# A change to a kernel

A Trainium2 kernel in Tile for eight cores. Each change is traced through the code before it is run; then its result is given, and at the end why.

## The inputs

From the reference program:

~~~python
kernel_name = 'mk_seq_preln_d1_jaxref_r8_572a75'
~~~

The reference program's inputs, by name, type and shape, before any split over the cores:

~~~text
L0_attn_x: bfloat16 [8, 1024, 128]
L0_attn_Wq: bfloat16 [1024, 128]
L0_attn_Wk: bfloat16 [1024, 128]
L0_attn_Wv: bfloat16 [1024, 128]
L0_attn_Wg: bfloat16 [8, 128]
L0_attn_bg: bfloat16 [8]
L0_attn_Wdl: bfloat16 [96, 128]
L0_attn_Lparam: bfloat16 [8, 12]
L0_attn_Wo: bfloat16 [128, 1024]
L0_attn_ln_g: bfloat16 [128]
L0_attn_ln_b: bfloat16 [128]
L0_ffn_Wg: bfloat16 [128, 8]
L0_ffn_bg: bfloat16 [8]
L0_ffn_We: bfloat16 [8, 128, 128]
L0_ffn_be: bfloat16 [8, 128]
~~~

## The kernel

This version passes the check below.

~~~python
import contextlib
import ml_dtypes
import numpy as np
import concourse.bass as bass
import concourse.tile as tile
from concourse import mybir
BF = mybir.dt.bfloat16
F32 = mybir.dt.float32
I32 = mybir.dt.int32
AF = mybir.ActivationFunctionType
OP = mybir.AluOpType
NB, H, D = 8, 8, 128
EPS = 1e-5
SKIP_LOG = -32.0
NEG = -30000.0
PAD = 112
TW = 136
FC, FW = 1024, 1024
def input_shard_spec():
    return {"L0_attn_x": (("core_a", "core_b", "hbm"), None, None)}
def _level(d):
    return np.minimum(np.where(d <= 0, 0, np.floor(np.log2(np.maximum(d, 1))).astype(int) + 1), 10)
def _toeplitz(c, w, levels, limit=None):
    t = np.zeros((128, w), np.float32)
    v = np.arange(w)
    for tau in range(8):
        d = tau + c - v
        lv = _level(d)
        for r, l in enumerate(levels):
            t[tau * 12 + r] = (lv == l) & (d >= 0)
        t[tau * 12 + 8] = d < 0 if limit is None else d <= limit + tau
        t[tau * 12 + 9 : tau * 12 + 12] = 1.0
    return t
def _consts():
    bf = ml_dtypes.bfloat16
    ident = np.eye(128, dtype=np.float32)
    cmat = ident - 1.0 / 128.0
    sel = np.zeros((128, 16), np.float32)
    gn = np.zeros((128, 8, 16), np.float32)
    for k in range(3):
        for h in range(8):
            sel[72 + k * 8 + h, h] = 1.0
            sel[72 + k * 8 + h, 8 + h] = -1.0
            gn[72 + k * 8 + h, h] = -1.0
    cb = np.concatenate([ident, cmat, sel, gn.reshape(128, 128), _toeplitz(120, TW, list(range(8)))], axis=1).astype(bf)
    rc = np.zeros((32, 8, 8, 64), np.float32)
    for k in range(3):
        for h in range(8):
            rc[k * 8 + h, :, h, :] = -1.0
    far = np.stack([_toeplitz(FC, FW, [7, 8, 9, 10], 112 + 8 * g2) for g2 in range(2)], axis=1).astype(bf)
    i = np.arange(128)
    tri = np.concatenate([-(i[:, None] <= i[None, :]).astype(np.float32), -np.ones((128, 128), np.float32)], axis=1)
    return cb, tri, rc.reshape(32, -1).astype(bf), far
def kernel(tc, ins, outs):
    nc = tc.nc
    V, S, P, TE, SY = nc.vector, nc.scalar, nc.gpsimd, nc.tensor, nc.sync
    cb_np, tri_np, rc_np, far_np = _consts()
    cb_d = nc.inline_tensor(cb_np, name="cst_bf")
    tri_d = nc.inline_tensor(tri_np, name="cst_tri")
    rc_d = nc.inline_tensor(rc_np, name="cst_rows")
    far_d = nc.inline_tensor(far_np, name="cst_far")
    g = {k[3:]: v[tuple(slice(None) for _ in v.shape)] for k, v in ins.items()}
    out = outs[0][:, :, :]
    with contextlib.ExitStack() as ctx:
        cp = ctx.enter_context(tc.sbuf_pool(name="cp", bufs=1))
        wk = ctx.enter_context(tc.sbuf_pool(name="wk", bufs=4))
        sm = ctx.enter_context(tc.sbuf_pool(name="sm", bufs=3))
        ps = ctx.enter_context(tc.psum_pool(name="ps", bufs=1))
        BUFS = {"u": 2, "s": 1, "z": 1, "p": 1, "t": 3}
        def pt(tag, shape, dt=F32):
            return ps.tile(shape, dt, tag=tag, bufs=BUFS[tag], name=tag)
        S.preload_act_table_set("natural_log_exp_and_others")
        xr = cp.tile([128, NB, D], BF, name="xr")
        xv = g["attn_x"].rearrange("o (n p) d -> p (o n) d", p=128)
        cb = cp.tile([128, 400 + TW], BF, name="cb")
        wgd = cp.tile([104, D], BF, name="wgd")
        brow = cp.tile([128, 104], BF, name="brow")
        wq = cp.tile([128, H, D], BF, tag="wq", name="wq")
        wkk = cp.tile([128, H, D], BF, tag="wkk", name="wkk")
        wv = cp.tile([128, H, D], BF, name="wv")
        wo = cp.tile([128, H, D], BF, tag="wo", name="wo")
        we = cp.tile([128, 8, D], BF, name="we")
        tri = cp.tile([128, 256], F32, name="tri")
        R = [cp.tile([128, 8, H, 64], BF, name=f"R{q}") for q in range(2)]
        ident, cmat = cb[:, 0:128], cb[:, 128:256]
        sel, nsel = cb[:, 256:264], cb[:, 264:272]
        gn = cb[:, 272:400]
        toe = [cb[:, 408:536], cb[:, 400:528]]
        ones = cp.tile([128, 128], BF, name="ones")
        C = cp.tile([128, NB, 16, H], BF, name="C")
        xTp = cp.tile([128, PAD + NB * D], BF, name="xTp")
        CT = cp.tile([128, PAD + NB * D], BF, name="CT")
        xn = cp.tile([128, NB, D], BF, name="xn")
        xsA = cp.tile([128, 7, NB, D], BF, name="xsA")
        xsh = [xsA[:, c] for c in range(7)] + [xn[:]]
        onef = cp.tile([8, 1], F32, name="onef")
        L = [cp.tile([128, 4, 2, 128], BF, name=f"L{i}") for i in range(4)]
        lng = cp.tile([128, D], BF, name="lng")
        lnb = cp.tile([128, D], BF, name="lnb")
        wgf = cp.tile([128, 8], BF, name="wgf")
        bgf = cp.tile([128, 8], BF, name="bgf")
        be = cp.tile([128, D], BF, name="be")
        gts = [cp.tile([128, 2, 128], BF, name=f"gt{i}") for i in range(3)]
        def fill(i):
            src = CT[96:120, 64 * i : 64 * i + 176]
            P.tensor_copy(L[i % 4][96:120], bass.AP(src.tensor, src.offset, [src.ap[0], [16, 4], [0, 2], [1, 128]]))
        st = cp.tile([128, NB, 6], F32, name="st")
        mv = cp.tile([128, NB, 2], F32, name="mv")
        rs = cp.tile([128, NB], F32, name="rs")
        wgT = cp.tile([128, 104], BF, name="wgT")
        zg = cp.tile([128, NB, 8], F32, name="zg")
        sg = cp.tile([128, NB, 8], F32, name="sg")
        M = cp.tile([128, H, D], BF, name="M")
        def stats(lo, hi):
            for n in range(lo, hi):
                V.bn_stats(out=st[:, n, :], in_=xr[:, n, :])
        def aggr(lo, hi):
            for n in range(lo, hi):
                V.bn_aggr(out=mv[:, n, :], in_=st[:, n, :])
        def rstd(q):
            sl = slice(4 * q, 4 * q + 4)
            S.activation(rs[:, sl], mv[:, sl, 1], AF.Ln, bias=EPS)
            S.activation(rs[:, sl], rs[:, sl], AF.Exp, scale=-0.5)
        def norm(lo, hi):
            for n in range(lo, hi):
                V.tensor_scalar(xn[:, n, :], xr[:, n, :], mv[:, n, 0:1], rs[:, n : n + 1], OP.subtract, OP.mult)
        def flip_mm(q):
            p = pt("sz"[q], [128, 4, D], BF)
            for n in range(4):
                TE.transpose(p[:, n, :], xn[:, 4 * q + n, :], ident)
            return p
        def flip_evac(q, p):
            V.tensor_copy(xTp[:, PAD + 512 * q : PAD + 512 * q + 512], p[:].rearrange("p n d -> p (n d)"))
        def flip(q):
            flip_evac(q, flip_mm(q))
        def zproj(q):
            p = zbias()
            zmain(q, p)
            return p
        def zbias():
            p = pt("u", [128, 4, 104])
            for n in range(4):
                TE.matmul(p[:, n, 0:8], ones[:], brow[:, 0:8], start=n == 0, stop=False, skip_group_check=True)
                TE.matmul(
                    p[:, n, 8:104], ones[:], brow[:, 8:104].rearrange("p (h l) -> p l h", h=H),
                    start=False, stop=False, skip_group_check=True,
                )
            return p
        def zmain(q, p):
            for n in range(4):
                TE.matmul(
                    p[:, n, :], xTp[:, PAD + 128 * (4 * q + n) : PAD + 128 * (4 * q + n + 1)], wgT[:],
                    start=False, stop=n == 3, skip_group_check=True,
                )
        def softplus_exp(q, p, zl, lo, hi, between=lambda k: None):
            sl = slice(4 * q, 4 * q + 4)
            S.activation(zg[:, sl], p[:, :, 0:8], AF.Abs)
            S.activation(zl[:], p[:, :, 8 + 8 * lo : 8 + 8 * hi], AF.Abs)
            between(0)
            S.activation(zg[:, sl], zg[:, sl], AF.Exp, scale=-1.0)
            between(1)
            S.activation(zl[:], zl[:], AF.Exp, scale=-1.0)
            S.activation(zg[:, sl], zg[:, sl], AF.Ln, bias=1.0)
            S.activation(zl[:], zl[:], AF.Ln, bias=1.0)
        def softplus_g(q, p):
            sl = slice(4 * q, 4 * q + 4)
            V.scalar_tensor_tensor(sg[:, sl], p[:, :, 0:8], 0.0, zg[:, sl], OP.max, OP.add)
        def softplus_l(q, p, zl, lo, hi):
            V.scalar_tensor_tensor(zl[:], p[:, :, 8 + 8 * lo : 8 + 8 * hi], 0.0, zl[:], OP.max, OP.add)
        def loglam(q, Cd, zl, n):
            sl = slice(4 * q, 4 * q + 4)
            S.activation(Cd[:, sl, 0:n, :].rearrange("p n l h -> p n (l h)"), zl[:], AF.Ln, bias=1e-18)
        ra = cp.tile([128, NB, H], F32, name="ra")
        pre = cp.tile([128, NB, H], F32, name="pre")
        def prefix(q):
            if q == 0:
                V.tensor_tensor(pre[:, 2], sg[:, 0], sg[:, 1], OP.add)
                V.tensor_copy(pre[:, 1], sg[:, 0])
            for n in (range(3, 5) if q == 0 else range(5, 8)):
                V.tensor_tensor(pre[:, n], pre[:, n - 1], sg[:, n - 1], OP.add)
        def cums(q):
            lo = max(4 * q, 1)
            pg = pt("t", [128, 4, H])
            TE.matmul(pg[:], tri[:, 0:128], sg[:, 4 * q : 4 * q + 4], start=True, stop=False, skip_group_check=True)
            TE.matmul(
                pg[:, lo - 4 * q : 4, :], tri[:, 128:256], pre[:, lo : 4 * q + 4], start=False, stop=True, skip_group_check=True
            )
            return pg
        def split(q, pg, between=lambda: None):
            sl = slice(4 * q, 4 * q + 4)
            def two(ap):
                return ap.unsqueeze(2).to_broadcast([128, 4, 2, H])
            V.tensor_copy(C[:, sl, 9:13:3, :], two(pg[:]))
            V.tensor_tensor(ra[:, sl], pg[:], C[:, sl, 9, :], OP.subtract)
            between()
            V.tensor_copy(C[:, sl, 10:14:3, :], two(ra[:, sl]))
            V.tensor_tensor(C[:, sl, 11, :], ra[:, sl], C[:, sl, 10, :], OP.subtract)
            V.tensor_tensor(C[:, sl, 14, :], ra[:, sl], C[:, sl, 10, :], OP.subtract)
        def crows(q, Csrc, CTpd):
            pc = pt("t", [128, 4, 128], BF)
            for n in range(4):
                TE.transpose(pc[:, n, :], Csrc[:, 4 * q + n].rearrange("p r h -> p (r h)"), ident)
            for e, lo in ((V.tensor_copy, 0), (S.copy, 2)):
                e(
                    CTpd[:, :, 16 * lo : 16 * lo + 32].rearrange("p t (n g) -> p n g t", n=2),
                    pc[0:96, lo : lo + 2].rearrange("p n (g t) -> p n g t", t=8),
                )
            return pc
        def scatter(CTpd, Rdst, engs):
            for tau in range(8):
                engs[tau].dma_start(out=Rdst[tau * 12 : (tau + 1) * 12, tau, :, :], in_=CTpd[:, tau, :])
        CTp = [cp.tile([96, 8, 64], BF, name=f"CTp{q}") for q in range(2)]
        def ct_evac(q, pc):
            S.copy(CT[:, PAD + 512 * q : PAD + 512 * q + 512], pc[:].rearrange("p n t -> p (n t)"))
        def mm_h(dst, lhs, rhs, q, tag, scale=None):
            p = pt(tag, [128, 4, 128])
            for h in range(4):
                TE.matmul(p[:, h, :], lhs[:, q * 4 + h, :], rhs(q * 4 + h), start=True, stop=True)
            return p, dst[:, q * 4 : q * 4 + 4, :]
        def qproj(tb, name="Qp", bufs=NB, tags="zz", engs="SS"):
            Qp = wk.tile([128, H, 128], BF, name=name, bufs=bufs)
            for q in range(2):
                p = pt(tags[q], [128, 4, 128])
                for h in range(4):
                    TE.matmul(
                        p[:, h, :], M[:, q * 4 + h, :], xTp[:, bass.ds(tb * 128 + PAD, 128)], start=True, stop=True
                    )
                if engs[q] == "S":
                    S.copy(Qp[:, q * 4 : q * 4 + 4, :], p[:])
                else:
                    V.tensor_copy(Qp[:, q * 4 : q * 4 + 4, :], p[:])
            return Qp
        woT = cp.tile([128, H, D], BF, name="woT")
        N_ = cp.tile([128, H, D], BF, name="N_")
        weR = cp.tile([128, 8, D], BF, tag="wo", name="weR")
        wgc = cp.tile([128, 8], BF, name="wgc")
        weT = cp.tile([128, 8, D], BF, name="weT")
        def wprep(k, tag="p"):
            if k < 2:
                p, d = mm_h(woT, wo, lambda h: cmat, k, tag)
                S.copy(d, p[:])
            elif k < 4:
                p, d = mm_h(N_, wv, lambda h: woT[:, h, :], k - 2, tag)
                (S.copy if k == 2 else V.tensor_copy)(d, p[:])
            else:
                p = pt("p", [128, 8, D], BF)
                for h in range(8):
                    TE.transpose(p[:, h, :], we[:, h, :], ident)
                V.tensor_copy(weR[:], p[:])
                p = pt("p", [128, 8])
                TE.matmul(p[:], cmat, wgf[:], start=True, stop=True)
                V.tensor_copy(wgc[:], p[:])
                for q in range(2):
                    p = pt("p", [128, 4, D])
                    TE.matmul(p[:], cmat, weR[:, 4 * q : 4 * q + 4, :], start=True, stop=True)
                    (V.tensor_copy if q else S.copy)(weT[:, 4 * q : 4 * q + 4, :], p[:])
        def win_u(i):
            Lt = L[i % 4]
            if 0 < i < 13:
                fill(i + 3)
            pw = pt("u", [128, 4, H, 16])
            for b in range(4):
                for g2 in range(2):
                    gi = (8 * i + 2 * b + g2) % 64
                    TE.matmul(
                        pw[:, b, :, 8 * g2 : 8 * g2 + 8], Lt[:, b, g2],
                        R[i // 8][:, :, :, gi].rearrange("p t h -> p h t"),
                        start=b + g2 == 0, stop=b + g2 == 4, skip_group_check=True,
                    )
            W = wk.tile([128, 4, H, 16], BF, name="W", bufs=3)
            S.activation(W[:], pw[:], AF.Exp)
            return W
        def win_s(i, W):
            pss = pt("s", [128, 4, H, 16])
            Qp = Qps[i // 2]
            for b in range(4):
                k = 16 * (4 * i + b)
                c = 64 * (i % 2) + 16 * b
                TE.matmul(
                    pss[:, b], xTp[:, k : k + 128], Qp[:, :, c : c + 16], start=b == 0, stop=b == 3, skip_group_check=True
                )
            A = wk.tile([128, 4, H, 16], BF, name="A", bufs=3)
            V.tensor_tensor(A[:], pss[:], W[:], OP.mult)
            return A
        def win_z(i, A, zs):
            pz = pt("z", [128, H, 64])
            for b in range(4):
                k = 4 * i + b
                TE.matmul(
                    pz[:, :, 16 * b : 16 * b + 16], xsh[k % 8][:, k // 8, :], A[:, b],
                    start=b == 0, stop=b == 3, skip_group_check=True,
                )
            S.copy(zs[:, :, 64 * (i % 2) : 64 * (i % 2) + 64], pz[:])
        ET = mybir.EngineType
        first = []
        with tc.manual_schedule(engines={ET.PE, ET.Activation, ET.DVE, ET.SP, ET.Pool}):
            SY.dma_start(out=xr[:, 0:4, :], in_=xv[:, 0:4, :])
            S.dma_start(out=wgd[8:104, :], in_=g["attn_Wdl"])
            SY.dma_start(out=wgd[0:8, :], in_=g["attn_Wg"])
            S.dma_start(out=cb[:], in_=cb_d[:, :])
            SY.dma_start(out=xr[:, 4:8, :], in_=xv[:, 4:8, :])
            S.dma_start(out=wkk[:], in_=g["attn_Wk"].rearrange("(h s) d -> s h d", s=128))
            SY.dma_start(out=wq[:], in_=g["attn_Wq"].rearrange("(h s) d -> s h d", s=128))
            SY.dma_start(out=tri[:], in_=tri_d[:, :])
            SY.dma_start(out=R[0][96:128].rearrange("p t h n -> p (t h n)"), in_=rc_d[:, :])
            SY.dma_start(out=wo[:], in_=g["attn_Wo"].rearrange("o (h d) -> o h d", h=H))
            SY.dma_start(out=wv[:], in_=g["attn_Wv"].rearrange("(h s) d -> s h d", s=128))
            V.memset(R[0][0:96], 0.0)
            P.memset(brow[:], 0.0)
            P.dma_start(out=brow[0:1, 0:8], in_=g["attn_bg"].unsqueeze(0))
            P.dma_start(out=brow[0:1, 8:104], in_=g["attn_Lparam"].rearrange("h l -> (h l)").unsqueeze(0))
            P.memset(ones[:], 1.0)
            P.memset(onef[:], 1.0)
            P.memset(C[:, :, 8, :], NEG)
            P.memset(C[:, :, 15, :], 0.0)
            P.memset(xTp[:, 0:PAD], 0.0)
            P.memset(CT[:, 0:PAD], 0.0)
            P.memset(xsA[:, :, 0, :], 0.0)
            P.memset(R[1][0:96], 0.0)
            SY.dma_start(out=R[1][96:128].rearrange("p t h n -> p (t h n)"), in_=rc_d[:, :])
            stats(0, 4)
            aggr(0, 4)
            rstd(0)
            pw_ = pt("t", [128, 104], BF)
            TE.transpose(pw_[:], wgd[:], ident[0:104, 0:104])
            S.copy(wgT[:, 0:8], pw_[:, 0:8])
            S.copy(
                wgT[:, 8:104].rearrange("p (l h) -> p l h", h=H), pw_[:, 8:104].rearrange("p (h l) -> p l h", h=H)
            )
            stats(4, 7)
            norm(0, 4)
            flip(0)
            p0 = zproj(0)
            stats(7, 8)
            aggr(4, 8)
            zl0 = cp.tile([128, 4, 64], F32, name="zl0")
            zl1 = cp.tile([128, 4, 64], F32, name="zl1")
            def rstd1(k):
                if k == 0:
                    S.activation(rs[:, 4:8], mv[:, 4:8, 1], AF.Ln, bias=EPS)
                else:
                    S.activation(rs[:, 4:8], rs[:, 4:8], AF.Exp, scale=-0.5)
            def base(i):
                for g2 in range(2):
                    V.tensor_copy(L[i][:, :, g2, :], toe[g2].unsqueeze(1).to_broadcast([128, 4, 128]))
            base(0)
            def warm(k):
                p = pt("t", [128, 512])
                for _ in range(k):
                    TE.matmul(p[:], ident, xn[:, 0:4], start=True, stop=True)
            softplus_exp(0, p0, zl0, 0, 8, rstd1)
            pm0, dm0 = mm_h(M, wq, lambda h: wkk[:, h, :], 0, "p")
            pm1, dm1 = mm_h(M, wq, lambda h: wkk[:, h, :], 1, "u")
            norm(4, 6)
            softplus_g(0, p0)
            prefix(0)
            pg0 = cums(0)
            norm(6, 8)
            softplus_l(0, p0, zl0, 0, 8)
            fp1 = flip_mm(1)
            p1 = zbias()
            warm(2)
            loglam(0, C, zl0, 8)
            S.mul(dm0, pm0[:], float(1.0 / np.sqrt(128.0)))
            S.mul(dm1, pm1[:], float(1.0 / np.sqrt(128.0)))
            def shift(c, e):
                dl = 16 * (7 - c)
                e.dma_start(out=xsh[c][dl:128, 0:NB], in_=xn[0 : 128 - dl, 0:NB])
                SY.dma_start(out=xsh[c][0:dl, 1:NB], in_=xn[128 - dl : 128, 0 : NB - 1])
            for c in range(4):
                shift(c, P)
            split(0, pg0, lambda: flip_evac(1, fp1))
            pc0 = crows(0, C, CTp[0])
            zmain(1, p1)
            scatter(CTp[0], R[0], [SY, P, SY, P, SY, P, SY, P])
            softplus_exp(1, p1, zl1, 0, 8)
            ct_evac(0, pc0)
            for c in range(4, 7):
                shift(c, SY)
            base(1)
            Qps = {0: qproj(0, tags="zp", engs="SV")}
            fill(0)
            fill(1)
            base(2)
            warm(4)
            softplus_g(1, p1)
            prefix(1)
            pg1 = cums(1)
            softplus_l(1, p1, zl1, 0, 8)
            base(3)
            fill(2)
            loglam(1, C, zl1, 8)
            wprep(0, "s")
            wprep(1, "p")
            warm(1)
            split(1, pg1)
            SY.dma_start(out=we[:], in_=g["ffn_We"].rearrange("e o i -> o e i"))
            SY.dma_start(out=lng[:], in_=g["attn_ln_g"].partition_broadcast(128))
            SY.dma_start(out=lnb[:], in_=g["attn_ln_b"].partition_broadcast(128))
            SY.dma_start(out=wgf[:], in_=g["ffn_Wg"])
            SY.dma_start(out=bgf[:], in_=g["ffn_bg"].partition_broadcast(128))
            pc1 = crows(1, C, CTp[1])
            ct_evac(1, pc1)
            scatter(CTp[1], R[1], [SY] * 8)
            fill(3)
            xres = cp.tile([128, NB, D], BF, name="xres")
            P.tensor_copy(xres[:], xn[:])
            xb = cp.tile([128, NB, D], F32, name="xb")
            W0 = win_u(0)
            A0 = win_s(0, W0)
            W1 = win_u(1)
            Qps[1] = qproj(1, tags="zp", engs="SV")
            A1 = win_s(1, W1)
            pf = pt("t", [8, 56])
            TE.matmul(pf[:], sel, CT[:, PAD + 128 : PAD + 1024 : 16], start=True, stop=False)
            TE.matmul(pf[:], nsel, CT[:, PAD + 15 : PAD + 911 : 16], start=False, stop=True)
            fl = sm.tile([8, 56], F32, name="fl")
            fc = sm.tile([8, 1], F32, name="fc")
            V.tensor_scalar(fl[:], pf[:], SKIP_LOG, 0.0, OP.is_gt, OP.add, accum_out=fc[:])
            pf2 = pt("t", [1, 1])
            TE.matmul(pf2[:], fc[:], onef[:], start=True, stop=True)
            fi = sm.tile([1, 1], I32, name="fi")
            V.tensor_copy(fi[:], pf2[:])
            first = [A0, A1]
        P.memset(be[:], 0.0)
        SY.dma_start(out=be[0:8, :], in_=g["ffn_be"])
        for t_ in gts:
            P.memset(t_[:], 0.0)
        outb = [cp.tile([128, D], BF, name=f"outb{k}") for k in range(NB)]
        PIECES = [(0, 1), (2, 3), (4, 5), (6,), (7,)]
        gath = [cp.tile([64, 8, 2, D], BF, name=f"gath{k}") for k in range(NB)]
        def far_path():
            far = cp.tile([128, 2, FW], BF, name="far")
            SY.dma_start(out=far[:], in_=far_d[:, :, :])
            R2 = cp.tile([128, 8, H, 128], BF, name="R2")
            V.memset(R2[:], 0.0)
            C2 = cp.tile([128, NB, 16, H], BF, name="C2")
            V.memset(C2[:], 0.0)
            zf_ = cp.tile([128, 4, 32], F32, name="zf_")
            CTp2 = cp.tile([96, 8, 64], BF, name="CTp2")
            V.tensor_copy(C2[:, :, 8:12, :], C[:, :, 8:12, :])
            for q in range(2):
                p = zproj(q)
                softplus_exp(q, p, zf_, 7, 11)
                softplus_l(q, p, zf_, 7, 11)
                loglam(q, C2, zf_, 4)
                crows(q, C2, CTp2)
                scatter(CTp2, R2[:, :, :, 64 * q : 64 * q + 64], [SY] * 8)
            xacc = cp.tile([128, NB, D], F32, name="xacc")
            P.tensor_copy(xacc[:], xn[:])
            with tc.For_i(1, NB, 1) as tb:
                Qf = qproj(tb, "Qf", 1)
                with tc.For_i(0, tb, 1) as kt:
                    dv = nc.s_assert_within((kt - tb) * 128 + FC, 128, 896)
                    zf = wk.tile([128, H, 128], BF, name="zf", bufs=1)
                    for hf in range(2):
                        pw = pt("u", [128, 4, H, 16])
                        for gg in range(8):
                            TE.matmul(
                                pw[:, gg // 2, :, 8 * (gg % 2) : 8 * (gg % 2) + 8],
                                far[:, gg % 2, bass.ds(dv - (64 * hf + 8 * gg), 128)],
                                R2[:, :, :, bass.ds(tb * 16 + (8 * hf + gg), 1)].rearrange("p t h o -> p h (t o)"),
                                start=gg == 0, stop=False, skip_group_check=True,
                            )
                        for b in range(4):
                            TE.matmul(
                                pw[:, b].rearrange("p h t -> p (h t)"), CT[:, bass.ds(kt * 128 + PAD, 128)], gn,
                                start=False, stop=b == 3, skip_group_check=True,
                            )
                        W = wk.tile([128, 4, H, 16], BF, name="W2", bufs=2)
                        S.activation(W[:], pw[:], AF.Exp)
                        pss = pt("s", [128, 4, H, 16])
                        for b in range(4):
                            c = 64 * hf + 16 * b
                            TE.matmul(
                                pss[:, b], xTp[:, bass.ds(kt * 128 + PAD, 128)], Qf[:, :, c : c + 16],
                                start=b == 0, stop=b == 3, skip_group_check=True,
                            )
                        A = wk.tile([128, 4, H, 16], BF, name="A2", bufs=2)
                        V.tensor_tensor(A[:], pss[:], W[:], OP.mult)
                        pz = pt("z", [128, 4, H, 16])
                        TE.matmul(
                            pz[:], xn[:, bass.ds(kt, 1), :].rearrange("p o d -> p (o d)"), A[:], start=True, stop=True
                        )
                        S.copy(zf[:, :, 64 * hf : 64 * hf + 64].rearrange("p h (b t) -> p b h t", b=4), pz[:])
                    py = pt("t", [128, D])
                    for h in range(H):
                        TE.matmul(py[:], zf[:, h, :], N_[:, h, :], start=h == 0, stop=h == H - 1)
                    xa = xacc[:, bass.ds(tb, 1), :].rearrange("p o d -> p (o d)")
                    V.tensor_tensor(xa, xa, py[:], OP.add)
            V.tensor_copy(xres[:], xacc[:])
        def tail(tbs, zss, cc):
            n, t0 = len(tbs), tbs[0]
            pb = pt("s" if t0 == 7 else "t", [128, 512])
            py = pb[:, 0 : 128 * n].rearrange("p (n d) -> p n d", n=n)
            px = pb[:, 256 : 256 + 64 * n].bitcast(BF).rearrange("p (n d) -> p n d", n=n)
            pl = pb[:, 384 : 384 + 8 * n].rearrange("p (n e) -> p n e", n=n)
            q1 = sm.tile([128, n], F32, name="q1")
            r1 = sm.tile([128, n], F32, name="r1")
            sq = sm.tile([128, D], BF, name="sq", bufs=2)
            for j in range(n):
                TE.matmul(py[:, j], ident, xres[:, t0 + j, :], start=True, stop=False, skip_group_check=True)
                for h in range(H):
                    TE.matmul(py[:, j], zss[j][:, h, :], N_[:, h, :], start=False, stop=h == H - 1, skip_group_check=True)
                S.activation(sq[:], py[:, j], AF.Square, accum_out=q1[:, j : j + 1])
            S.activation(r1[:], q1[:], AF.Ln, bias=EPS, scale=1.0 / D)
            S.activation(r1[:], r1[:], AF.Exp, scale=-0.5)
            yield
            t1 = sm.tile([128, n, D], F32, name="t1")
            x1 = sm.tile([128, n, D], F32, name="x1")
            x1b = sm.tile([128, n, D], BF, name="x1b")
            su = sm.tile([128, n], F32, name="su")
            for j in range(n):
                V.scalar_tensor_tensor(t1[:, j], py[:, j], r1[:, j : j + 1], lng[:], OP.mult, OP.mult)
                V.scalar_tensor_tensor(
                    x1b[:, j], t1[:, j], 1.0, xb[:, t0 + j, :], OP.mult, OP.add, accum_out=su[:, j : j + 1]
                )
            P.tensor_tensor(x1[:], t1[:], xb[:, t0 : t0 + n, :], OP.add)
            yield
            for j in range(n):
                TE.transpose(px[:, j], x1b[:, j], ident)
            x2T = sm.tile([128, n, D], BF, name="x2T")
            S.copy(x2T[:], px)
            q2 = sm.tile([128, n], F32, name="q2")
            r2 = sm.tile([128, n], F32, name="r2")
            for j in range(n):
                S.activation(sq[:], x1b[:, j], AF.Square, bias=su[:, j : j + 1], scale=-float(D), accum_out=q2[:, j : j + 1])
            S.activation(r2[:], q2[:], AF.Ln, bias=EPS, scale=float(D) ** -3)
            S.activation(r2[:], r2[:], AF.Exp, scale=-0.5)
            yield
            for j in range(n):
                TE.matmul(pl[:, j], x2T[:, j], wgc[:], start=True, stop=True, skip_group_check=True)
            lg = sm.tile([128, n, 8], F32, name="lg")
            m8 = sm.tile([128, n, 8], F32, name="m8")
            for j in range(n):
                V.scalar_tensor_tensor(lg[:, j], pl[:, j], r2[:, j : j + 1], bgf[:], OP.mult, OP.add)
            for j in range(n):
                V.max(out=m8[:, j], in_=lg[:, j])
            dl = sm.tile([128, n, 8], F32, name="dl")
            V.tensor_tensor(dl[:], lg[:], m8[:, :, 0:1].to_broadcast([128, n, 8]), OP.subtract)
            ex = sm.tile([128, n, 8], F32, name="ex")
            S.activation(ex[:], dl[:], AF.Exp)
            yield
            eg = sm.tile([128, n, 8], F32, name="eg")
            gs = sm.tile([128, n], F32, name="gs")
            gt = gts[(t0 // 2) % 3]
            for j in range(n):
                V.scalar_tensor_tensor(
                    eg[:, j], lg[:, j], m8[:, j, 1:2], ex[:, j], OP.is_ge, OP.mult, accum_out=gs[:, j : j + 1]
                )
            V.tensor_copy(gt[:, 0:n, 0:8], eg[:])
            er = sm.tile([128, n, 8], F32, name="er")
            V.tensor_tensor(er[:], eg[:], r2[:].unsqueeze(2).to_broadcast([128, n, 8]), OP.mult)
            gr = sm.tile([128, n], F32, name="gr")
            V.reciprocal(gr[:], gs[:])
            for j in range(n):
                TE.transpose(px[:, j], gt[:, j], ident)
            gT = sm.tile([128, n, 128], BF, name="gT")
            V.tensor_copy(gT[:], px)
            yield
            prs, dgs = [], []
            while t0 == 4 and not done:
                yield
            for j in range(n):
                pr = sm.tile([128, 8, D], BF, name="pr")
                dg = cp.tile([128, 4, D], BF, tag=("wq", "wkk")[(t0 + j) % 2], name="dg")
                prs.append(pr)
                dgs.append(dg)
                for q in range(2):
                    tag = {4: "uu", 5: "pu", 6: "zu", 7: "zp"}.get(t0 + j, "pp")[q]
                    pp = pt(tag, [128, 4, D])
                    TE.matmul(pp[:], x2T[:, j], weT[:, q * 4 : q * 4 + 4, :], start=True, stop=True)
                    if q and t0 >= 6:
                        for e in range(4, 8):
                            S.mul(pr[:, e, :], pp[:, e - 4, :], er[:, j, e : e + 1])
                    elif q:
                        S.mul(pr[:, 4:8, :], pp[:], r2[:, j : j + 1])
                        P.tensor_tensor(
                            dg[:], ident.unsqueeze(1).to_broadcast([128, 4, D]),
                            eg[:, j, 4:8].unsqueeze(2).to_broadcast([128, 4, D]), OP.mult,
                        )
                    else:
                        V.tensor_tensor(pr[:, 0:4, :], pp[:], er[:, j, 0:4].unsqueeze(2).to_broadcast([128, 4, D]), OP.mult)
                    yield
            for j in range(n):
                TE.matmul(py[:, j], gT[:, j], be[:], start=True, stop=False, skip_group_check=True)
                for e in range(8):
                    TE.matmul(
                        py[:, j], ident if e < 4 or t0 >= 6 else dgs[j][:, e - 4, :], prs[j][:, e, :],
                        start=False, stop=e == 7, skip_group_check=True,
                    )
                V.scalar_tensor_tensor(outb[t0 + j][:], py[:, j], gr[:, j : j + 1], x1[:, j], OP.mult, OP.add)
            for k in tbs:
                cc.remote_dma_broadcast_einops(
                    gath[k][:], outb[k][:].rearrange_multi_partition("(p j) f -> p j f", j=2),
                    remote_sem=cc.sems[k], repeat="R p j f -> S p R j f",
                )
                cc.wait_inc(cc.sems[k], 16, acquire=[gath[k][:]])
                SY.dma_start(
                    out=out[:, k * 128 : (k + 1) * 128, :].rearrange("b (p j) d -> p b (j d)", j=2),
                    in_=gath[k][:].rearrange("p b j d -> p b (j d)"),
                )
        live, done = [], []
        LEAD = {6: 0, 7: 0}
        def start(piece):
            live.append((piece[0], tail(piece, [zs[n] for n in piece], cc)))
        def slot():
            for t_ in list(live):
                with tc.high_priority(offset=LEAD.get(t_[0], 0)):
                    if next(t_[1], "end") == "end":
                        live.remove(t_)
        zs, Ap = {}, None
        for i in range(16):
            tb = i // 2
            if i % 2 == 0:
                zs[tb] = wk.tile([128, H, 128], BF, name="zs", bufs=6)
            if i < 2:
                A = first[i]
            else:
                W = win_u(i)
                slot()
                A = win_s(i, W)
            slot()
            if i > 0:
                win_z(i - 1, Ap, zs[(i - 1) // 2])
            Ap = A
            if i == 2:
                flag = nc.values_load(fi[0:1, 0:1], min_val=0, max_val=448)
                with tc.If(flag > 0):
                    far_path()
                cc = ctx.enter_context(
                    tc.collective(replica_groups=[list(range(8))], shared_outs=[t_[:] for t_ in gath], sems=NB)
                )
            if 2 <= i < 10:
                P.tensor_tensor(xb[:, i - 2, :], xr[:, i - 2, :], lnb[:], OP.add)
            if 0 < i < 7:
                Qps[i + 1] = qproj(i + 1, tags="uu", engs="SV")
            if 1 <= i < 4:
                wprep(1 + i)
            slot()
            if i in (4, 8, 12):
                start(PIECES[i // 4 - 1])
        start((6,))
        win_z(15, Ap, zs[7])
        done.append(True)
        slot()
        start((7,))
        while live:
            slot()
~~~

## The check

Each version is built for the chip and then run in the instruction-level simulator with its race detector on. The run must end, and the outputs must be finite and agree with the reference within bounds. A version can fail by a data race, a semaphore race, a deadlock, NaN or inf, wrong values, a read of memory that it has not written, or a refusal by the build. The simulator fills memory that was never written with NaN and refuses most reads of bytes that still belong to an earlier tile. Tile gives a tile its slot at its first write; tiles of one tag take their slots in the order in which the code first writes them, while other ready work may be reordered; a deadlock over slots is found when the kernel is built. The race detector takes semaphore waits and drains, with what follows from them, as order. Queue order serves between TensorE's matmuls and transposes, except in the row-tile case below; on another engine it does not order a compute instruction's write after an earlier compute instruction's read, whatever the distance. It also counts as data races, when nothing orders them, two engines on one PSUM bank and 32-partition quadrant, reads included; two matmuls from different row tiles of one tiling mode into one bank and quadrant; and two Pool instructions in which different Q7 cores both read or both write the same 16 partitions, the cores being counted from each operand's start partition. A wait on an engine's compute instruction covers its earlier compute instructions. Most reads of SBUF or PSUM bytes last written under another tensor's name are refused, padding included.

## Change 1, to the kernel above

~~~diff
--- before.py
+++ after.py
@@ -209,7 +209,7 @@
         def scatter(CTpd, Rdst, engs):
             for tau in range(8):
                 engs[tau].dma_start(out=Rdst[tau * 12 : (tau + 1) * 12, tau, :, :], in_=CTpd[:, tau, :])
-        CTp = [cp.tile([96, 8, 64], BF, name=f"CTp{q}") for q in range(2)]
+        CTp = [cp.tile([96, 8, 64], BF, tag=f"CTp{q}", name=f"CTp{q}") for q in range(2)]
         def ct_evac(q, pc):
             S.copy(CT[:, PAD + 512 * q : PAD + 512 * q + 512], pc[:].rearrange("p n t -> p (n t)"))
         def mm_h(dst, lhs, rhs, q, tag, scale=None):
@@ -232,7 +232,7 @@
             return Qp
         woT = cp.tile([128, H, D], BF, name="woT")
         N_ = cp.tile([128, H, D], BF, name="N_")
-        weR = cp.tile([128, 8, D], BF, tag="wo", name="weR")
+        weR = cp.tile([128, 8, D], BF, name="weR")
         wgc = cp.tile([128, 8], BF, name="wgc")
         weT = cp.tile([128, 8, D], BF, name="weT")
         def wprep(k, tag="p"):
@@ -241,12 +241,13 @@
                 S.copy(d, p[:])
             elif k < 4:
                 p, d = mm_h(N_, wv, lambda h: woT[:, h, :], k - 2, tag)
-                (S.copy if k == 2 else V.tensor_copy)(d, p[:])
-            else:
-                p = pt("p", [128, 8, D], BF)
+                V.tensor_copy(d, p[:])
+            elif k == 4:
+                p = pt(tag, [128, 8, D], BF)
                 for h in range(8):
                     TE.transpose(p[:, h, :], we[:, h, :], ident)
                 V.tensor_copy(weR[:], p[:])
+            else:
                 p = pt("p", [128, 8])
                 TE.matmul(p[:], cmat, wgf[:], start=True, stop=True)
                 V.tensor_copy(wgc[:], p[:])
@@ -305,6 +306,8 @@
             SY.dma_start(out=R[0][96:128].rearrange("p t h n -> p (t h n)"), in_=rc_d[:, :])
             SY.dma_start(out=wo[:], in_=g["attn_Wo"].rearrange("o (h d) -> o h d", h=H))
             SY.dma_start(out=wv[:], in_=g["attn_Wv"].rearrange("(h s) d -> s h d", s=128))
+            SY.dma_start(out=we[:], in_=g["ffn_We"].rearrange("e o i -> o e i"))
+            SY.dma_start(out=wgf[:], in_=g["ffn_Wg"])
             V.memset(R[0][0:96], 0.0)
             P.memset(brow[:], 0.0)
             P.dma_start(out=brow[0:1, 0:8], in_=g["attn_bg"].unsqueeze(0))
@@ -377,12 +380,13 @@
             ct_evac(0, pc0)
             for c in range(4, 7):
                 shift(c, SY)
+            wprep(4, "s")
             base(1)
             Qps = {0: qproj(0, tags="zp", engs="SV")}
             fill(0)
             fill(1)
             base(2)
-            warm(4)
+            warm(2)
             softplus_g(1, p1)
             prefix(1)
             pg1 = cums(1)
@@ -394,10 +398,8 @@
             wprep(1, "p")
             warm(1)
             split(1, pg1)
-            SY.dma_start(out=we[:], in_=g["ffn_We"].rearrange("e o i -> o e i"))
             SY.dma_start(out=lng[:], in_=g["attn_ln_g"].partition_broadcast(128))
             SY.dma_start(out=lnb[:], in_=g["attn_ln_b"].partition_broadcast(128))
-            SY.dma_start(out=wgf[:], in_=g["ffn_Wg"])
             SY.dma_start(out=bgf[:], in_=g["ffn_bg"].partition_broadcast(128))
             pc1 = crows(1, C, CTp[1])
             ct_evac(1, pc1)
@@ -409,6 +411,8 @@
             W0 = win_u(0)
             A0 = win_s(0, W0)
             W1 = win_u(1)
+            wprep(2, "p")
+            wprep(3, "z")
             Qps[1] = qproj(1, tags="zp", engs="SV")
             A1 = win_s(1, W1)
             pf = pt("t", [8, 56])
@@ -437,7 +441,7 @@
             C2 = cp.tile([128, NB, 16, H], BF, name="C2")
             V.memset(C2[:], 0.0)
             zf_ = cp.tile([128, 4, 32], F32, name="zf_")
-            CTp2 = cp.tile([96, 8, 64], BF, name="CTp2")
+            CTp2 = cp.tile([96, 8, 64], BF, tag="CTp0", name="CTp2")
             V.tensor_copy(C2[:, :, 8:12, :], C[:, :, 8:12, :])
             for q in range(2):
                 p = zproj(q)
@@ -635,8 +639,8 @@
                 P.tensor_tensor(xb[:, i - 2, :], xr[:, i - 2, :], lnb[:], OP.add)
             if 0 < i < 7:
                 Qps[i + 1] = qproj(i + 1, tags="uu", engs="SV")
-            if 1 <= i < 4:
-                wprep(1 + i)
+            if i == 2:
+                wprep(5)
             slot()
             if i in (4, 8, 12):
                 start(PIECES[i // 4 - 1])
~~~

### Trace

1. Hunks in order.
- `CTp` tiles get explicit tags `CTp0` and `CTp1` in `cp` (bufs=1).
- `weR` leaves tag `wo` and gets its own slot.
- `wprep`: k=2 and k=3 both evacuate on Vector. k=4 now only transposes `we` into `weR`, with a PSUM tag as argument. k=5 makes `wgc` and `weT` on tag `p`.
- The `we` and `wgf` loads move up the SY queue.
- `wprep(4, "s")` is added before `base(1)`, and `warm(4)` becomes `warm(2)`.
- `wprep(2, "p")` and `wprep(3, "z")` are added after `win_u(1)`.
- `CTp2` takes tag `CTp0`.
- In the main loop, `wprep(1 + i)` for i = 1..3 becomes `wprep(5)` at i = 2.

2. Space. `weR` adds 2048 bytes per partition and `CTp2` gives back 1024. The sum, rounded to 32 bytes:
- `cp` inputs and constants: xr 2048, cb 1088, wgd 256, brow 224, wq/wkk/wv/wo/we 10240, tri 1024, R 16384, ones 256: 31520.
- C 2048, xTp and CT 4544, xn 2048, xsA 14336, onef 32, L 8192, lng and lnb 512, wgf and bgf 64, be 256, gts 1536: running 65088.
- st, mv, rs 288, wgT 224, zg and sg 512, M 2048, ra and pre 512, CTp 2048, woT, N_, weR, weT 8192, wgc 32, zl 2048: running 80992.
- xres 2048, xb 4096, outb 2048, gath 32768, far 4096, R2 16384, C2 2048, zf_ 512, xacc 4096: 149088.
- `wk`: Qp 16384, Qf 2048, W and A 6144, zf 2048, W2 and A2 4096, zs 12288: 43008.
- `sm`: t1 and x1 6144, x1b, x2T, gT 4608, pr 6144, fl 672, sq 512, the small tiles 2016: 20096.

The total is 212192. The Trainium skill's SBUF page gives about 208 KiB usable, or about 212,800, so about 600 bytes remain. Without the `CTp0` sharing the total would be 213216 and would not fit. A few activation bias constants of 32 bytes each would still fit; any larger hidden reservation is not printed.

3. `CTp2` on the slot of `CTp[0]`. Could it overwrite bytes still being scattered? The last readers of `CTp[0]` are the eight DMAs of `scatter(CTp[0], R[0], ...)`. `CTp2` is first written by `crows(q, C2, CTp2)` in `far_path`, so both the Vector and the Scalar copy must wait for those DMAs. They depend on nothing inside the If. Nothing reads `CTp[0]` later, since `R[0]` holds the data.
Are old bytes read under the new name? The two copies cover columns 0..31 and 32..63 of all eight `t`, on partitions 0..95: the whole [96, 8, 64]. For q=1 the same tile is rewritten after the q=0 scatters, an ordinary tracked write after read.
If the branch is not taken, no later tile wants tag `CTp0`.

4. The moved loads. `we` and `wgf` are fresh single-use tiles, so their DMAs wait on no earlier tile. The SY entries behind them, such as the `R[1]` constant rows and the shifts, are merely issued later. Each consumer waits on its own completion: `we` in k=4 and `wgf` in k=5 both come after in the text.

5. `wprep(4, "s")`. The tile [128, 8, 128] bf16 is 2048 bytes, exactly one bank. Transposing bf16 to bf16 is legal, and each 128-element run is even and aligned, as pairwise writing of two-byte elements needs.
Order on tag `s`: `flip_mm(0)`, `wprep(4)`, `wprep(0)`, `win_s(0)`. `flip_evac(0)` frees the first on Vector much earlier. The eight transposes come after `zmain(1, p1)`, and `V.tensor_copy(weR[:], p[:])` follows the Vector half of `crows(0)`.
Can Vector and TensorE wait on each other? That copy needs only the transposes. They need `we`, `ident` and the freed slot. Vector's earlier work, `split(0)`, `flip_evac(1, fp1)` and the `crows` copy, needs TensorE work already ahead in its order. `wprep(0, "s")` then waits for the `weR` copy, which comes before `base(1)` on Vector. There is no cycle.

6. `warm(2)` only drops matmuls into a `t` tile that nobody reads. The tile is still written, so its slot passes on normally.

7. `wprep(2, "p")` and `wprep(3, "z")`. Their inputs are `wv`, loaded early, and `woT`, whose halves come from `wprep(0, "s")` and `wprep(1, "p")` before this point.
Tag `p`: pm0, the second half of `qproj(0)`, `wprep(1)`, `wprep(2)`, then the second half of `qproj(1)`. Tag `z`: `flip_mm(1)`, the first half of `qproj(0)`, `wprep(3)`, the first half of `qproj(1)`, later `win_z(0)`.
Could the manual order lock? TensorE runs win_u(0), win_s(0), win_u(1), wprep(2), wprep(3), qproj(1), win_s(1). Vector runs A0, the two N_ copies, the `qproj(1)` copy, A1. Scalar runs Exp W0, Exp W1, then the `qproj(1)` copy. `wprep(2)` needs `wprep(1)`'s earlier Scalar copy; `wprep(3)` needs `qproj(0)`'s Scalar copy. `qproj(1)` needs the two Vector copies, which need only A0 and the wprep matmuls. Every wait points backwards.
`N_` halves 0:4 and 4:8 are both written before `far_path` or any tail reads `N_[:, h, :]`.

8. Vector in place of Scalar for k=2 reads one fp32 PSUM operand and writes bf16 SBUF, which is legal. Each PSUM tag slot is a full bank, and 2+1+1+1+3 = 8 banks, so two live tiles share no bank. The matmuls are full 128-row ones, so no row-tile conflict arises.

9. `wprep(5)` at i=2. It reads `wgf`, `cmat` and `weR`, all written in the manual section. It writes `wgc` and both halves of `weT`. The first piece starts at i=4, so `wgc` in its fourth stage and `weT` in its sixth follow in program order. i=2 occurs exactly once. k=0..5 are now called in the order 4, 0, 1, 2, 3, 5; every producer precedes its consumer.

10. The removed `wo` sharing. `weR` used to wait for `wprep(0)` and `wprep(1)` to finish reading `wo`. With its own bytes that wait is not needed, which matters because `wprep(4)` now precedes them; the old tag would have made a cycle here.

11. Weighing. No unordered access, wrong operand or slot cycle remains. The riskiest new access is `CTp2` over `CTp[0]`, closed by the release after `scatter(CTp[0], R[0], ...)` and the full write in `crows`. The residual risk is the SBUF margin of about 600 bytes. The forecast is that the version will pass.

Verdict before the run: it passes the check (chance of passing: 85 in 100).

### Result

The version passed the check.

## Why change 1 passed

A near version deadlocked:

~~~text
concourse.bass_interp.DeadlockException: Deadlock detected!
Tile weR_151 (needed by I-337, InstTensorCopy from kernel.py::249) is waiting for a slot of tag 'wo' of pool 'cp' (bufs=1); all of that tag's slots are held by wo_114.
If the tiles on a line above must be live at the same time, raise bufs= for their tag or give some of them another tag.
Core 0, ins I-338, InstTensorCopy from kernel.py::348 deadlocked waiting for instruction I-337, InstTensorCopy from kernel.py::249 to start in instruction I-338
Core 0, ins I-339, InstTensorCopy from kernel.py::348 deadlocked waiting for instruction I-338, InstTensorCopy from kernel.py::348 to start in instruction I-339
[cut]
~~~

From that version to this one:

~~~diff
--- before.py
+++ after.py
@@ -210,5 +210,5 @@
             for tau in range(8):
                 engs[tau].dma_start(out=Rdst[tau * 12 : (tau + 1) * 12, tau, :, :], in_=CTpd[:, tau, :])
-        CTp = [cp.tile([96, 8, 64], BF, name=f"CTp{q}") for q in range(2)]
+        CTp = [cp.tile([96, 8, 64], BF, tag=f"CTp{q}", name=f"CTp{q}") for q in range(2)]
         def ct_evac(q, pc):
             S.copy(CT[:, PAD + 512 * q : PAD + 512 * q + 512], pc[:].rearrange("p n t -> p (n t)"))
@@ -233,5 +233,5 @@
         woT = cp.tile([128, H, D], BF, name="woT")
         N_ = cp.tile([128, H, D], BF, name="N_")
-        weR = cp.tile([128, 8, D], BF, tag="wo", name="weR")
+        weR = cp.tile([128, 8, D], BF, name="weR")
         wgc = cp.tile([128, 8], BF, name="wgc")
         weT = cp.tile([128, 8, D], BF, name="weT")
@@ -442,5 +442,5 @@
             V.memset(C2[:], 0.0)
             zf_ = cp.tile([128, 4, 32], F32, name="zf_")
-            CTp2 = cp.tile([96, 8, 64], BF, name="CTp2")
+            CTp2 = cp.tile([96, 8, 64], BF, tag="CTp0", name="CTp2")
             V.tensor_copy(C2[:, :, 8:12, :], C[:, :, 8:12, :])
             for q in range(2):
~~~

The riskiest point is the early `wprep(4, "s")`, which now precedes `wprep(0, "s")` and `wprep(1, "p")`, the matmuls that read `wo`. The line that keeps it right is `weR = cp.tile([128, 8, D], BF, name="weR")`: `weR` has its own slot and waits for no reader of `wo`.

The near version still had `tag="wo"` there, with bufs=1. Its message says that `weR_151`, needed by I-337, an InstTensorCopy, waits for a slot held by `wo_114`. I-337 is `V.tensor_copy(weR[:], p[:])`, the only copy in the code that writes `weR`. The slot comes free only after the `wo` matmuls. `wprep(0, "s")` needs the single `s` slot that `wprep(4, "s")` holds until that copy has read it. `wprep(1, "p")` also needs the `qproj(0)` Vector copy, queued behind I-337. I-338 and I-339, whose line 348 counts to the copy in `base`, are the two copies of `base(1)` and stand behind it too.

In the earlier passing kernel the shared tag was safe: k=4 ran at i = 3, after all readers of `wo`.

The deciding rule, from the message and the code: a tile's first write waits until the earlier tile of its one-slot tag is released. The new slot costs 2048 bytes; `CTp2` on `tag="CTp0"` returns 1024.

On a chip. No chip run of this version is shown, and a pass in the simulator leaves that open.

The trace in hindsight. Step 10 decided it: the old tag "would have made a cycle here", and the near version's message shows the deadlock on that slot; step 5 closed the remaining `s` slot and Vector order. Step 2 recounts to 212192 of about 212,800 bytes, about 600 spare. The result settles its doubt about a larger hidden reservation: this version fits. That it would not fit at 213216 without the `CTp0` sharing is not run, and rests on the page's approximate 208 KiB. The `CTp2` reuse in step 3 holds by the code; whether the run took the `far_path` branch is not shown. No step rests on a guess or on left-out lines.

To carry over. When a change moves a tile's first write earlier, check whether its one-slot tag is still held by a tile whose last readers now come later on the same queues or need a PSUM slot that the moved work holds.
